# A change to a kernel

A Trainium2 kernel in raw Bass. Each change is traced through the code before it is run; then its result is given, and at the end why.

## The inputs

The reference program's inputs, by name, type and shape:

~~~text
x: float32 [16, 256, 512]
ctx_2048: float32 [16, 256, 512]
L0_attn_Wq: float32 [512, 512]
L0_attn_bq: float32 [512]
L0_attn_Wk: float32 [512, 512]
L0_attn_bk: float32 [512]
L0_attn_Wv: float32 [512, 512]
L0_attn_bv: float32 [512]
L0_attn_Wo: float32 [512, 512]
L0_attn_bo: float32 [512]
L0_attn_slopes: float32 [16]
L0_xattn_ssm_kernel: float32 [32, 512]
L0_xattn_D: float32 [32]
L0_ffn_router_gate: float32 [8, 512]
L0_ffn_expert_gate_up: float32 [8, 512, 512]
L0_ffn_expert_down: float32 [8, 256, 512]
~~~

## The kernel

This version passes the check below. Parts that the changes do not touch are left out, as marked.

~~~python
from contextlib import ExitStack
import concourse.bass as bass
from concourse import mybir
F32 = mybir.dt.float32
F32R = mybir.dt.float32r
BF16 = mybir.dt.bfloat16
I32 = mybir.dt.int32
U32 = mybir.dt.uint32
ALU = mybir.AluOpType
ACT = mybir.ActivationFunctionType
AX_X = mybir.AxisListType.X
P = 128
# ... lines 13 to 17 left out
def wait_apart(engine, semaphore, value, passed):
    engine.wait_ge(semaphore, value)
    engine.sem_inc(passed, 1)
# ... lines 21 to 33 left out
        last = pool.tensor_tensor(out, out, scratch, ALU.mult)
# ... lines 35 to 38 left out
def build_decoder(nc, x, ctx_t, wq_t, bq, wk_t, bk, wv_t, bv, wo_t, bo, slopes,
                  ssm_kernel, ssm_d, router_t, gate_up, down, out):
    B, T, E = x.shape
    H = slopes.shape[0]
    DH = E // H
    TT = T // P
    EC = E // P
    NT = B * TT
    HPC = P // DH
    Q_SCALE = DH ** -0.5
    SH = ssm_kernel.shape[0]
# ... lines 50 to 55 left out
    with ExitStack() as whole:
        def sem(name):
            return whole.enter_context(nc.semaphore(name))
        def sbuf(name, shape, dt=F32, scope=whole):
            return scope.enter_context(nc.sbuf_tensor(name, shape, dt))
        def psum(name, shape, scope):
            return scope.enter_context(nc.psum_tensor(name, shape, F32))
        passed = sem("passed")
# ... lines 64 to 84 left out
        kernel_pad = nc.dram_tensor("kernel_pad", [SH, P + E], F32)
# ... lines 86 to 93 left out
        with ExitStack() as scope:
            def sb(name, shape, dt=F32):
                return sbuf(name, shape, dt, scope)
            WEIGHT_BUFS = 2
            wq, wk, wv = [[sb(f"{name}_{part}", [P, EC, E], F32R) for part in ("hi", "lo")]
                          for name in ("wq", "wk", "wv")]
            xn_t = [sb(f"xn_t_{part}", [P, EC, T], F32R) for part in ("hi", "lo")]
            q_hi, q_lo, k_hi, k_lo = [sb(name, [P, EC, T], F32R) for name in ("q_hi", "q_lo", "k_hi", "k_lo")]
            x_in = [sb(f"x_in{i}", [P, TT, E]) for i in range(2)]
            xn = sb("xn", [P, TT, E])
            x1_stats_of = sb("x1_stats_of", [P, TT, 6])
            x1_moments_of = sb("x1_moments_of", [P, TT, 2])
            stats = sb("stats", [P, TT, 6])
            moments = sb("moments", [P, TT, 2])
            rstd = sb("rstd", [P, TT])
            x_mid = [sb(f"x_mid{i}", [P, TT, E]) for i in range(2)]
# ... lines 110 to 116 stand in the diff
            dist_neg = sb("dist_neg", [P, T + P])
            alibi = [sb(f"alibi{i}", [P, T + P]) for i in range(2)]
            kernel_row = sb("kernel_row", [SH, P + E])
            d_col = sb("d_col", [SH, 1])
            q_stack = sb("q_stack", [3 * DH, HPC, EC, T], F32R)
            k_stack = sb("k_stack", [3 * DH, HPC, EC, T], F32R)
            v = [sb(f"v{i}", [P, TT, E]) for i in range(2)]
# ... lines 124 to 136 left out
            o_norm = sb("o_norm", [P, HPC, T])
            o_t = [sb(f"o_t_{part}", [P, EC, T], F32R) for part in ("hi", "lo")]
# ... lines 139 to 148 left out
            small_load = sem("small_load")
            kernel_store = sem("kernel_store")
# ... lines 151 to 155 left out
            kernel_ready = sem("kernel_ready")
            stats_ready = sem("stats_ready")
            moments_ready = sem("moments_ready")
            rstd_ready = sem("rstd_ready")
            rstd_step = sem("rstd_step")
            xn_ready = sem("xn_ready")
            bias_added = sem("bias_added")
            xt_done = sem("xt_done")
            xt_kept = sem("xt_kept")
            q_done = sem("q_done")
            q_kept = sem("q_kept")
            k_done = sem("k_done")
            k_kept = sem("k_kept")
            v_done = sem("v_done")
            v_kept = sem("v_kept")
            inv_spread = sem("inv_spread")
            inv_kept = sem("inv_kept")
            inv_wide_ready = sem("inv_wide_ready")
            o_hi_kept = sem("o_hi_kept")
            o_lo_kept = sem("o_lo_kept")
            wo_done = sem("wo_done")
            x1_ready = sem("x1_ready")
            x1_stats = sem("x1_stats")
            x1_aggregated = sem("x1_aggregated")
            x1_moments = sem("x1_moments")
            x1_rstd_step = sem("x1_rstd_step")
            scores_ready = sem("scores_ready")
# ... lines 183 to 188 left out
            o_kept = sem("o_kept")
            def after(k, par):
                return (k, 1) if par == 0 else (k + 1, 0)
            def before(k, par):
                return (k, 0) if par == 1 else (k - 1, 1)
            def batch(k, par):
                return k * 2 + par
# ... lines 196 to 215 stand in the diff
                def load_x(k, par):
                    b = batch(k, par)
                    if not (isinstance(k, int) and k == 0):
                        sp.wait_ge(xn_ready, b * TT - TT)
                        sp.wait_ge(bias_added, b * TT - TT)
                    sp.dma_start(x_in[par][:], x_tiles[:, ds(b * TT, TT), :]).then_inc(x_load[par], 16)
                def store_x1(k, par):
                    b = batch(k, par)
                    sp.wait_ge(x1_ready, b * TT + TT)
                    sp.dma_start(x1_tiles[:, ds(b * TT, TT), :], x_mid[par][:]).then_inc(x1_stored[par], 16)
# ... lines 226 to 228 left out
                for src in (wq_t, wk_t, wv_t, wo_t):
                    for half in range(2):
                        if n >= WEIGHT_BUFS:
                            sp.wait_ge(w_ready, n + 1 - WEIGHT_BUFS)
                        if src is wo_t:
                            by_quad = src.rearrange("(c r d) f -> c d r f", c=EC, r=HPC)
                            for c in range(EC):
                                sp.dma_start(w_in[n % WEIGHT_BUFS][c * DH:c * DH + DH, :, :],
                                             by_quad[c][:, 2 * half:2 * half + 2, :]).then_inc(w_load[n % WEIGHT_BUFS], 16)
                        else:
                            sp.dma_start(w_in[n % WEIGHT_BUFS][:],
                                         src.rearrange("(h c p) f -> h p c f", h=2, p=P)[half])\
                                .then_inc(w_load[n % WEIGHT_BUFS], 16)
# ... lines 242 to 257 stand in the diff
                    sp.wait_ge(stack_load[r], B * STACK_LOADS)
                for par in range(2):
                    sp.wait_ge(x1_stored[par], GB // 2 * 16)
# ... lines 261 to 263 left out
                for par in range(2):
                    store_x1(B // 2 - 1, par)
                for par in range(2):
                    sp.wait_ge(x1_stored[par], B // 2 * 16)
                sp.wait_ge(kernel_store, 16)
            @block.gpsimd
            def _(pool):
# ... lines 271 to 275 left out
                pool.memset(kernel_row[:, 0:P], 0.0).then_inc(kernel_ready, 1)
# ... lines 277 to 279 left out
                def rstd_of(k, par):
                    wait_apart(pool, moments_ready, batch(k, par) * TT + TT, passed)
                    reciprocal_sqrt(pool, rstd[:], moments[:, :, 1], var_eps[:, 0:TT], newton[:, 0:TT], rstd_step,
# ... lines 283 to 313 stand in the diff
                    if not is_first(k, par):
                        wait_apart(pool, inv_spread, b * 2, passed)
                    for tt in range(TT):
# ... lines 317 to 332 stand in the diff
                reciprocal_sqrt(pool, all_rstd[:, 0:GT], all_moments[:, 0:GT, 1], var_eps[:, 0:GT], newton[:, 0:GT],
# ... lines 334 to 345 stand in the diff
                                last = pe.transpose(ps_proj[:, half, c * T + tt * P:c * T + tt * P + P],
# ... lines 347 to 356 stand in the diff
                    for e in range(EC):
                        for w_part, x_part in PARTS:
                            last = pe.matmul(ps_proj[:, half, c * T:c * T + T], w[w_part][:, e, f * P:f * P + P],
                                             xn_t[x_part][:, e, :], start=(e == 0 and w_part == x_part == 0),
                                             stop=(e == EC - 1 and w_part == 1))
                    if c == 1:
                        last.then_inc(done, 1)
                def token_rows(rows, w, tt, piece):
                    for e in (2 * piece, 2 * piece + 1):
                        for x_part, w_part in PARTS:
                            last = pe.matmul(ps_proj[:, tt, :], rows[x_part][:, e, tt * P:tt * P + P], w[w_part][:, e, :],
# ... lines 368 to 393 stand in the diff
                def scores(k, par, h):
                    b = batch(k, par)
                    r, c = h // EC, h % EC
                    if c == 0:
                        pe.wait_ge(stack_load[r], b * STACK_LOADS + STACK_LOADS)
                    if not is_first(k, par, h):
                        pe.wait_ge(max_ready, head(k, par, h) - 1)
# ... lines 401 to 403 left out
                    last.then_inc(scores_ready, 1)
                def probs_transposes(k, par, h):
                    pe.wait_ge(probs_ready, head(k, par, h) + 1)
# ... lines 407 to 413 left out
                def pv(k, par, r):
                    b = batch(k, par)
                    if r == 0:
                        pe.wait_ge(v_kept, b * TT + TT)
                    if r % 2 == 0 and not is_first(k, par):
                        pe.wait_ge(o_kept, b * 2 - 1 + r // 2)
                    for parity in range(2):
                        pe.wait_ge(probs_t_kept[parity], b * (H // 2) + (r + 1) * (HPC // 2))
                    for jt in range(TT):
                        for c in range(EC):
                            h = r * EC + c
                            features = slice(HEADS[h] * DH, HEADS[h] * DH + DH)
# ... lines 426 to 498 stand in the diff
                        f = 2 * half + c
                        dve.wait_ge(q_kept, n + (2 + c))
                        dve.scalar_tensor_tensor(q_lo[:, f, :], ps_proj[:, half, c * T:c * T + T], bq_col[:, f:f + 1],
                                                 q_hi[:, f, :], ALU.add, ALU.subtract).then_inc(q_kept, 1)
                def keep_k_lo(k, par, half):
                    n = batch(k, par) * (2 * EC) + half * 4
                    for c in range(2):
                        f = 2 * half + c
# ... lines 507 to 515 stand in the diff
                    dve.tensor_scalar(alibi[h % 2][:], dist_neg[:], slope_scaled[:, HEADS[h]:HEADS[h] + 1], None,
                                      ALU.mult).then_inc(alibi_ready, 1)
                def score_max(k, par, h):
                    g = head(k, par, h)
                    if not is_first(k, par, h):
                        dve.wait_ge(probs_ready, g - 1)
                    dve.wait_ge(alibi_ready, g + 1)
                    wait_apart(dve, scores_ready, g + 1, passed)
# ... lines 524 to 528 left out
                def keep_probs_t(k, par, h):
                    g = head(k, par, h)
                    dve.wait_ge(probs_t_ready, g + 1)
                    if not (is_first(k, par) and h < 2 * EC):
                        dve.wait_ge(pv_ready, quad(k, par, h // EC) - 1)
                    dve.tensor_copy(probs_t[h % (2 * HPC)][:], ps_probs_t[h % 2][:]).then_inc(probs_t_kept[h % 2], 1)
                def invert_sums(k, par):
                    b = batch(k, par)
                    dve.wait_ge(probs_ready, b * H + H)
                    dve.reciprocal(inv_sum[:], row_sum[par][:]).then_inc(inv_ready, 1)
                def normalise_o(k, par):
                    b = batch(k, par)
                    for half in range(2):
                        dve.wait_ge(pv_ready, b * HPC + 2 * half + 2)
                        dve.wait_ge(inv_kept, b * 2 + (half + 1))
# ... lines 544 to 576 stand in the diff
                            score_max(*nxt, 0)
                        if h + 2 < H:
# ... lines 579 to 611 stand in the diff
                def split_lo(n):
                    w, half = halves[n]
# ... lines 614 to 628 stand in the diff
                dve.wait_ge(alibi_step, 2)
                dve.tensor_tensor(dist_neg[:], dist_neg[:], dist[:], ALU.min).then_inc(alibi_step, 1)
                dve.tensor_scalar(slope_scaled[:], slope_row[:], 1 / Q_SCALE, None, ALU.mult).then_inc(alibi_step, 1)
                dve.tensor_tensor(kernel_row[:, P:P + 1], kernel_row[:, P:P + 1], d_col[:],
                                  ALU.add).then_inc(kernel_ready, 2)
                for half in range(2):
                    keep_q_lo(0, 0, half)
                split_lo(4)
# ... lines 637 to 644 stand in the diff
                head_alibi(0, 0, 0)
                head_alibi(0, 0, 1)
                score_max(0, 0, 0)
                dve.wait_ge(free_rows_store, 16)
                steps(dve, step)
                last = (B // 2 - 1, 1)
                if H - 1 in VECTOR_HEADS:
                    keep_probs_t(*last, H - 1)
                invert_sums(*last)
                normalise_o(*last)
# ... lines 655 to 670 stand in the diff
                        for r in range(HPC):
                            act.wait_ge(stack_load[r], batch(k, par) * STACK_LOADS)
                    if half:
                        act.wait_ge(q_kept, batch(k, par) * (2 * EC) + 4)
                    for c in range(2):
                        f = 2 * half + c
                        act.activation(q_hi[:, f, :], ps_proj[:, half, c * T:c * T + T], ACT.Identity,
                                       bias=bq_col[:, f:f + 1]).then_inc(q_kept, 1)
                def keep_k_hi(k, par, half):
                    act.wait_ge(k_done, batch(k, par) * 2 + (half + 1))
                    if half == 0 and not is_first(k, par):
                        for r in range(HPC):
                            act.wait_ge(stack_load[r], batch(k, par) * STACK_LOADS)
                    if half:
                        act.wait_ge(k_kept, batch(k, par) * (2 * EC) + 4)
                    for c in range(2):
                        f = 2 * half + c
                        act.activation(k_hi[:, f, :], ps_proj[:, half, c * T:c * T + T], ACT.Identity,
                                       bias=bk_col[:, f:f + 1]).then_inc(k_kept, 1)
                def exponentials(k, par, h):
# ... lines 691 to 694 left out
                    for tt in range(TT):
                        last = act.activation(probs[h % 2][:, tt, :], neg_scores[h % 2][:, tt, :], ACT.Exp,
                                              bias=neg_max[par][:, h, tt:tt + 1], scale=-1.0,
                                              accum_out=row_sum[par][:, tt, h:h + 1])
                    last.then_inc(probs_ready, 1)
                def keep_probs_t(k, par, h):
                    g = head(k, par, h)
                    act.wait_ge(probs_t_ready, g + 1)
                    if not (is_first(k, par) and h < 2 * EC):
                        act.wait_ge(pv_ready, quad(k, par, h // EC) - 1)
                    act.activation(probs_t[h % (2 * HPC)][:], ps_probs_t[h % 2][:], ACT.Copy).then_inc(probs_t_kept[h % 2], 1)
                def keep_inverses(k, par):
                    for half in range(2):
                        act.wait_ge(inv_spread, batch(k, par) * 2 + (half + 1))
# ... lines 709 to 719 stand in the diff
                            keep_probs_t(*prev, H - 1)
                        if h and h - 1 not in VECTOR_HEADS:
                            keep_probs_t(k, par, h - 1)
                        if h + 1 < H:
# ... lines 724 to 744 stand in the diff
                def split_hi(n):
                    w, half = halves[n]
                    act.wait_ge(w_load[n % WEIGHT_BUFS], n // WEIGHT_BUFS * 16 + (EC * 16 if w is wo else 16))
                    act.activation(w[0][:, 2 * half:2 * half + 2, :], w_in[n % WEIGHT_BUFS][:], ACT.Copy)\
# ... lines 749 to 764 stand in the diff
                act.wait_ge(w_ready, 8)
                act.wait_ge(free_rows_store, 16)
                act.wait_ge(alibi_step, 4)
                steps(act, step)
                if H - 1 not in VECTOR_HEADS:
                    keep_probs_t(B // 2 - 1, 1, H - 1)
                keep_inverses(B // 2 - 1, 1)
# ... lines 772 to 781 left out
            def sb(name, shape, dt=F32):
                return sbuf(name, shape, dt, scope)
# ... lines 784 to 861 left out
                def x_transposes(g, k, par):
                    n = k * 2 + (par + g * GB)
                    pe.wait_ge(c_xn, n * TT + TT)
                    pe.wait_ge(c_xt_kept, n + (1 - 2 + XT_START))
                    for c in range(EC):
                        for tt in range(TT):
                            last = pe.transpose(ps_y[par][:, c, tt * P:tt * P + P], xn_g[par][:, tt, c * P:c * P + P],
                                                ident[:])
                    last.then_inc(c_xt_done, 1)
# ... lines 871 to 920 left out
                def normalise(g, k, par):
                    n = k * 2 + (par + g * GB)
                    dve.wait_ge(c_xt_done, n + (1 - 2 + XT_DONE_START))
                    for tt in range(TT):
                        t = n * TT + tt
                        dve.tensor_scalar(xn_g[par][:, tt, :], row(x_res, t), all_moments[:, ds(t, 1), 0], all_rstd[:, ds(t, 1)],
                                          ALU.subtract, ALU.mult).then_inc(c_xn, 1)
# ... lines 928 to 987 left out
            def sb(name, shape, dt=F32):
                return sbuf(name, shape, dt, scope)
# ... lines 990 to 1539 left out
def kernel(x, ctx_2048, L0_attn_Wq, L0_attn_bq, L0_attn_Wk, L0_attn_bk, L0_attn_Wv, L0_attn_bv,
# ... lines 1541 to 1545 left out
    B, T, E = x.shape
# ... lines 1547 to 1570 left out
~~~

## The check

Each version is built for the chip and then run in the instruction-level simulator with its race detector on. The run must end, and the outputs must be finite and agree with the reference within bounds. A version can fail by a data race, a semaphore race, a deadlock, NaN or inf, wrong values, a read of memory that it has not written, or a refusal by the build. The simulator fills memory that was never written with NaN and refuses most reads of bytes that still belong to an earlier tile.

## Change 1, to the kernel above

~~~diff
--- before.py
+++ after.py
@@ -110,7 +110,7 @@
             wo = [sb(f"wo_{part}", [P, EC, E], F32R) for part in ("hi", "lo")]
             bq_col = sb("bq_col", [P, EC])
             bk_col = sb("bk_col", [P, EC])
-            bv_row = sb("bv_row", [P, E])
+            bv_col = sb("bv_col", [P, HPC])
             bo_row = sb("bo_row", [P, E])
             slope_row = sb("slope_row", [P, H])
             slope_scaled = sb("slope_scaled", [P, H])
@@ -196,20 +196,27 @@
             def head(k, par, h):
                 return k * (2 * H) + (par * H + h)
             HEADS = [c * HPC + r for r in range(HPC) for c in range(EC)]
-            INV_SLOT, NORM_SLOT = 1, 2
-            O_SLOTS, Q_SLOTS, K_SLOTS, V_SLOTS = (4, 5, 5, 6), (7, 8, 8, 9), (9, 10, 10, 11), (12, 13, 14, 15)
-            VECTOR_HEADS = (1, 5, 9, 13)
+            SPREAD_SLOT, NORM_SLOT, O_LO_SLOT = 1, 2, 4
+            Q_SLOTS, K_SLOTS, O_SLOTS, V_SLOTS = (3, 4, 5, 6), (7, 8, 9, 10), (11, 11, 12, 12), (13, 14, 14, 15)
+            X1_SLOTS = (13, 14)
+            BIAS_SLOT, STATS_SLOTS, RSTD_SLOT, XN_SLOTS = 1, (6, 7), 7, (11, 12)
+            VECTOR_HEADS = (2, 6, 15)
             STACK_LOADS = 6 * 16
+            SMALL_LOADS = 10
+            def after_next(k, par):
+                return k + 1, par
             def quad(k, par, r):
                 return batch(k, par) * HPC + r
             def is_first(k, par, h=0):
                 return isinstance(k, int) and k == 0 and par == 0 and h < 2
             def steps(eng, emit):
-                emit(0, 0, False, True)
-                with eng.Fori(0, B // 2 - 1) as k:
-                    emit(k, 1, True, True)
-                    emit(k + 1, 0, True, True)
-                emit(B // 2 - 1, 1, True, False)
+                emit(0, 0, False, True, True)
+                with eng.Fori(0, B // 2 - 2) as k:
+                    emit(k, 1, True, True, True)
+                    emit(k + 1, 0, True, True, True)
+                emit(B // 2 - 2, 1, True, True, True)
+                emit(B // 2 - 1, 0, True, True, False)
+                emit(B // 2 - 1, 1, True, False, False)
             block = scope.enter_context(nc.Block())
             @block.sync
             def _(sp):
@@ -242,16 +249,30 @@
                         n += 1
                 sp.wait_ge(free_row_step, 2)
                 sp.dma_start(row_table.rearrange("(p k) c -> p k c", p=P), free_rows[:]).then_inc(free_rows_store, 16)
-                load_x(1, 0)
-                load_x(1, 1)
-                sp.wait_ge(kernel_ready, 3)
-                sp.dma_start(kernel_pad[:, :], kernel_row[:]).then_inc(kernel_store, 16)
-                with sp.Fori(2, B // 2) as k:
-                    for par in range(2):
-                        store_x1(k - 2, par)
-                        load_x(k, par)
-                for par in range(2):
-                    store_x1(B // 2 - 2, par)
+                def stack(k, par, r, q_part):
+                    sp.wait_ge(q_kept if q_part else k_kept, batch(k, par) * (2 * EC) + 2 * EC)
+                    if not is_first(k, par):
+                        sp.wait_ge(scores_ready, head(k, par, r * EC) + EC - H)
+                    to, parts = (q_stack, (q_hi, q_lo, q_hi)) if q_part else (k_stack, (k_hi, k_hi, k_lo))
+                    for n, part in enumerate(parts):
+                        sp.dma_start(to[n * DH:n * DH + DH, r, :, :].bitcast(F32),
+                                     part[r * DH:r * DH + DH, :, :].bitcast(F32))\
+                            .then_inc(stack_load[r], 16)
+                STACK_ORDER = ((0, True), (1, True), (0, False), (1, False), (2, True), (2, False), (3, True), (3, False))
+                def step(k, par, has_before, has_after, has_after_next):
+                    if has_after_next:
+                        load_x(*after_next(k, par))
+                    if not has_before:
+                        sp.wait_ge(kernel_ready, 3)
+                        sp.dma_start(kernel_pad[:, :], kernel_row[:]).then_inc(kernel_store, 16)
+                    if has_after:
+                        for r, q_part in STACK_ORDER:
+                            stack(*after(k, par), r, q_part)
+                    if has_before and has_after:
+                        store_x1(*before(k, par))
+                for r, q_part in STACK_ORDER:
+                    stack(0, 0, r, q_part)
+                steps(sp, step)
                 sp.wait_ge(v_done, B * TT)
                 sp.wait_ge(bias_added, B * TT)
                 for r in range(HPC):
@@ -283,31 +304,16 @@
                                     batch(k, par) * RSTD_OPS, rstd_ready, passed)
                 def add_output_bias(k, par):
                     b = batch(k, par)
-                    pool.wait_ge(small_load, 16 * 7)
-                    wait_apart(pool, xn_ready, b * TT + TT, passed)
+                    pool.wait_ge(small_load, 16 * SMALL_LOADS)
+                    wait_apart(pool, x_load[par], k * 16 + 16, passed)
                     if not (isinstance(k, int) and k == 0):
                         wait_apart(pool, x1_stored[par], k * 16, passed)
                         wait_apart(pool, x1_stats, b * TT - TT, passed)
                     for tt in range(TT):
                         pool.tensor_tensor(x_mid[par][:, tt, :], x_in[par][:, tt, :], bo_row[:], ALU.add)\
                             .then_inc(bias_added, 1)
-                def stack(k, par, r, q_part):
-                    b = batch(k, par)
-                    wait_apart(pool, q_kept if q_part else k_kept, b * (2 * EC) + 2 * EC, passed)
-                    if not is_first(k, par):
-                        wait_apart(pool, scores_ready, head(k, par, r * EC) + EC - H, passed)
-                    to, parts = (q_stack, (q_hi, q_lo, q_hi)) if q_part else (k_stack, (k_hi, k_hi, k_lo))
-                    for n, part in enumerate(parts):
-                        pool.dma_start(to[n * DH:n * DH + DH, r, :, :], part[r * DH:r * DH + DH, :, :])\
-                            .then_inc(stack_load[r], 16)
-                STACK_ORDER = [(0, True), (1, True), (2, True), (0, False), (1, False), (2, False), (3, True), (3, False)]
-                STACK_SLOTS = (8, 9, 10, 11, 12, 13, 14, 15)
                 rstd_of(0, 0)
                 rstd_of(0, 1)
-                add_output_bias(0, 0)
-                for r in range(HPC):
-                    for q_part in (True, False):
-                        stack(0, 0, r, q_part)
                 def widen_inverses(k, par):
                     b = batch(k, par)
                     wait_apart(pool, inv_ready, b + 1, passed)
@@ -317,16 +323,14 @@
                         last = pool.tensor_copy(inv_wide[:, tt, :].rearrange("p (h d) -> p h d", d=DH),
                                                 inv_sum[:, tt, :].unsqueeze(2).to_broadcast([P, H, DH]))
                     last.then_inc(inv_wide_ready, 1)
-                def step(k, par, has_before, has_after):
+                def step(k, par, has_before, has_after, has_after_next):
                     for i in range(H):
                         if has_before and i == 0:
                             widen_inverses(*before(k, par))
-                        if has_before and has_after and i == 1:
-                            rstd_of(*after(k, par))
-                        if has_after and i == 7:
-                            add_output_bias(*after(k, par))
-                        if has_after and i in STACK_SLOTS:
-                            stack(*after(k, par), *STACK_ORDER[STACK_SLOTS.index(i)])
+                        if i == BIAS_SLOT:
+                            add_output_bias(k, par)
+                        if has_after_next and i == RSTD_SLOT:
+                            rstd_of(*after_next(k, par))
                 steps(pool, step)
                 widen_inverses(B // 2 - 1, 1)
                 pool.wait_ge(x1_moments, GB)
@@ -334,12 +338,12 @@
                                 x1_rstd_step, 0, x1_rstd, passed)
             @block.tensor
             def _(pe):
-                def x_transposes(k, par, bank_read, read):
+                def x_transposes(k, par):
                     b = batch(k, par)
                     pe.wait_ge(xn_ready, b * TT + TT)
                     for half in range(2):
-                        if bank_read is not None:
-                            pe.wait_ge(bank_read, read + half)
+                        if not is_first(k, par):
+                            pe.wait_ge(v_kept, b * TT - TT + half + 1)
                         for c in range(2):
                             for tt in range(TT):
                                 e = 2 * half + c
@@ -347,10 +351,12 @@
                                                     xn[:, tt, e * P:e * P + P], ident[:])
                         last.then_inc(xt_done, 1)
                 PARTS = ((0, 0), (0, 1), (1, 0))
-                def q_or_k(k, par, half, c, w, done):
+                def q_or_k(k, par, half, c, w, done, inverses_read):
                     b = batch(k, par)
                     if c == 0 and w is wq:
                         pe.wait_ge(xt_kept, b * 4 + 4)
+                        if inverses_read:
+                            pe.wait_ge(inv_kept, b * 2 - 4 + half + 1)
                     elif c == 0:
                         pe.wait_ge(q_kept, b * (2 * EC) + (4 * half + 4))
                     f = 2 * half + c
@@ -368,26 +374,32 @@
                                              start=(e == 0 and w_part == x_part == 0),
                                              stop=(e == EC - 1 and x_part == 1))
                     return last
-                def v_rows(k, par, tt, piece):
+                def v_rows(k, par, tt, piece, rows_added):
                     if piece == 0:
                         pe.wait_ge(k_kept, batch(k, par) * (2 * EC) + (4 * tt + 4))
+                        if rows_added:
+                            pe.wait_ge(x1_ready, batch(k, par) * TT - 2 * TT + tt + 1)
                     last = token_rows(xn_t, wv, tt, piece)
                     if piece == 1:
                         last.then_inc(v_done, 1)
-                def spread_inverses(k, par, v_read):
+                def spread_inverses(k, par, has_after_next):
                     pe.wait_ge(inv_wide_ready, batch(k, par) + 1)
                     for half in range(2):
-                        if v_read is not None:
-                            pe.wait_ge(v_kept, v_read + half)
+                        if has_after_next:
+                            pe.wait_ge(xt_kept, batch(k, par) * 4 + (2 * 4 + 2 * half + 2))
+                        else:
+                            pe.wait_ge(x1_ready, batch(k, par) * TT - TT + half + 1)
                         for c in range(2):
                             r = 2 * half + c
                             for tt in range(TT):
                                 last = pe.transpose(ps_proj[:, half, c * T + tt * P:c * T + tt * P + P],
                                                     inv_wide[:, tt, r * P:r * P + P], ident[:])
                         last.then_inc(inv_spread, 1)
-                def output_rows(k, par, tt, piece):
+                def output_rows(k, par, tt, piece, keys_after):
                     if piece == 0:
-                        pe.wait_ge(o_lo_kept, batch(k, par) * 2 + 2)
+                        pe.wait_ge(o_lo_kept, batch(k, par) * 2 * EC // 2 + EC)
+                        if keys_after:
+                            pe.wait_ge(k_kept, batch(k, par) * (2 * EC) + 4 * EC + (4 * tt + 4))
                     last = token_rows(o_t, wo, tt, piece)
                     if piece == 1:
                         last.then_inc(wo_done, 1)
@@ -426,73 +438,68 @@
                             last = pe.matmul(ps_o[c * DH:c * DH + DH, r, :], v[par][:, jt, features],
                                              probs_t[h % (2 * HPC)][:, jt, :], start=(jt == 0), stop=(jt == TT - 1))
                     last.then_inc(pv_ready, 1)
-                def step(k, par, has_before, has_after):
+                def step(k, par, has_before, has_after, has_after_next):
                     b, prev, nxt = batch(k, par), before(k, par), after(k, par)
                     for h in range(H):
                         if h + 2 < H:
                             scores(k, par, h + 2)
                         elif has_after:
                             scores(*nxt, h + 2 - H)
-                        if has_before and h == INV_SLOT:
-                            spread_inverses(*prev, b * TT + 1)
-                        for n, slot in enumerate(O_SLOTS):
-                            if has_before and h == slot:
-                                output_rows(*prev, n // 2, n % 2)
-                        if has_after and h == O_SLOTS[-1]:
-                            if has_before:
-                                x_transposes(*nxt, x1_ready, b * TT - TT + 1)
-                            else:
-                                x_transposes(*nxt, v_kept, 1)
-                        if has_after:
-                            for n in range(4):
-                                if h == Q_SLOTS[n]:
-                                    q_or_k(*nxt, n // 2, n % 2, wq, q_done)
-                                if h == K_SLOTS[n]:
-                                    q_or_k(*nxt, n // 2, n % 2, wk, k_done)
-                                if h == V_SLOTS[n]:
-                                    v_rows(*nxt, n // 2, n % 2)
+                        if has_after and h == 0:
+                            x_transposes(*nxt)
+                        if has_before and h == SPREAD_SLOT:
+                            spread_inverses(*prev, has_after)
+                        for n in range(4):
+                            if has_after and h == Q_SLOTS[n]:
+                                q_or_k(*nxt, n // 2, n % 2, wq, q_done, has_before)
+                            if has_after and h == K_SLOTS[n]:
+                                q_or_k(*nxt, n // 2, n % 2, wk, k_done, False)
+                            if has_before and h == O_SLOTS[n]:
+                                output_rows(*prev, n // 2, n % 2, has_after)
+                            if has_after and h == V_SLOTS[n]:
+                                v_rows(*nxt, n // 2, n % 2, has_before)
                         probs_transposes(k, par, h)
                         if h and h % EC == 0:
                             pv(k, par, h // EC - 1)
                         elif h == 0 and has_before:
                             pv(*prev, HPC - 1)
                 pe.wait_ge(consts, 2)
-                x_transposes(0, 0, None, 0)
+                x_transposes(0, 0)
                 for w, done, halves in ((wq, q_done, 2), (wk, k_done, 4)):
                     pe.wait_ge(w_ready, halves)
                     for n in range(4):
-                        q_or_k(0, 0, n // 2, n % 2, w, done)
+                        q_or_k(0, 0, n // 2, n % 2, w, done, False)
                 pe.wait_ge(w_ready, 6)
                 for n in range(4):
-                    v_rows(0, 0, n // 2, n % 2)
+                    v_rows(0, 0, n // 2, n % 2, False)
                 pe.wait_ge(w_ready, 8)
                 scores(0, 0, 0)
                 scores(0, 0, 1)
                 steps(pe, step)
                 pv(B // 2 - 1, 1, HPC - 1)
-                spread_inverses(B // 2 - 1, 1, None)
+                spread_inverses(B // 2 - 1, 1, False)
                 for n in range(4):
-                    output_rows(B // 2 - 1, 1, n // 2, n % 2)
+                    output_rows(B // 2 - 1, 1, n // 2, n % 2, False)
             @block.vector
             def _(dve):
-                def token_stats(k, par):
+                def token_stats(k, par, tt):
                     dve.wait_ge(x_load[par], k * 16 + 16)
-                    for tt in range(TT):
-                        dve.bn_stats(stats[:, tt, :], x_in[par][:, tt, :]).then_inc(stats_ready, 1)
-                def token_moments(k, par):
+                    dve.bn_stats(stats[:, tt, :], x_in[par][:, tt, :]).then_inc(stats_ready, 1)
+                    if tt == 0:
+                        return
                     wait_apart(dve, stats_ready, batch(k, par) * TT + TT, passed)
-                    for tt in range(TT):
-                        dve.bn_aggr(moments[:, tt, :], stats[:, tt, :]).then_inc(moments_ready, 1)
+                    for t in range(TT):
+                        dve.bn_aggr(moments[:, t, :], stats[:, t, :]).then_inc(moments_ready, 1)
                 def normalise(k, par, tt):
                     dve.wait_ge(rstd_ready, batch(k, par) + 1)
                     dve.tensor_scalar(xn[:, tt, :], x_in[par][:, tt, :], moments[:, tt, 0:1], rstd[:, tt:tt + 1],
                                       ALU.subtract, ALU.mult).then_inc(xn_ready, 1)
-                def keep_t_lo(k, par, to, kept):
+                def keep_t_lo(k, par):
                     for half in range(2):
-                        dve.wait_ge(kept, batch(k, par) * 4 + (2 * half + 1))
-                        dve.tensor_tensor(to[1][:, 2 * half:2 * half + 2, :],
+                        dve.wait_ge(xt_kept, batch(k, par) * 4 + (2 * half + 1))
+                        dve.tensor_tensor(xn_t[1][:, 2 * half:2 * half + 2, :],
                                           ps_proj[:, half, :].rearrange("p (c t) -> p c t", t=T),
-                                          to[0][:, 2 * half:2 * half + 2, :], ALU.subtract).then_inc(kept, 1)
+                                          xn_t[0][:, 2 * half:2 * half + 2, :], ALU.subtract).then_inc(xt_kept, 1)
                 def keep_q_lo(k, par, half):
                     n = batch(k, par) * (2 * EC) + half * 4
                     for c in range(2):
@@ -507,9 +514,6 @@
                         dve.wait_ge(k_kept, n + (2 + c))
                         dve.scalar_tensor_tensor(k_lo[:, f, :], ps_proj[:, half, c * T:c * T + T], bk_col[:, f:f + 1],
                                                  k_hi[:, f, :], ALU.add, ALU.subtract).then_inc(k_kept, 1)
-                def keep_v(k, par, tt):
-                    dve.wait_ge(v_done, batch(k, par) * TT + (tt + 1))
-                    dve.tensor_tensor(v[par][:, tt, :], ps_proj[:, tt, :], bv_row[:], ALU.add).then_inc(v_kept, 1)
                 def head_alibi(k, par, h):
                     if not is_first(k, par, h):
                         dve.wait_ge(max_ready, head(k, par, h) - 1)
@@ -544,33 +548,30 @@
                         dve.tensor_tensor(o_norm[:, 2 * half:2 * half + 2, :], ps_o[:, 2 * half:2 * half + 2, :],
                                           inv_b[:, 2 * half:2 * half + 2, :], ALU.mult).then_inc(o_kept, 1)
                 def keep_o_lo(k, par):
-                    for half in range(2):
-                        dve.wait_ge(o_hi_kept, batch(k, par) * 2 + (half + 1))
-                        dve.tensor_tensor(o_t[1][:, 2 * half:2 * half + 2, :], o_norm[:, 2 * half:2 * half + 2, :],
-                                          o_t[0][:, 2 * half:2 * half + 2, :], ALU.subtract).then_inc(o_lo_kept, 1)
+                    for r in range(HPC):
+                        dve.wait_ge(o_hi_kept, batch(k, par) * HPC + (r + 1))
+                        dve.scalar_tensor_tensor(o_t[1][:, r, :], o_norm[:, r, :], bv_col[:, r:r + 1], o_t[0][:, r, :],
+                                                 ALU.add, ALU.subtract).then_inc(o_lo_kept, 1)
                 def add_attention(k, par, tt):
                     b = batch(k, par)
                     dve.wait_ge(wo_done, b * TT + (tt + 1))
                     dve.wait_ge(bias_added, b * TT + TT)
                     dve.tensor_tensor(x_mid[par][:, tt, :], ps_proj[:, tt, :], x_mid[par][:, tt, :],
                                       ALU.add).then_inc(x1_ready, 1)
-                def x1_statistics(k, par):
+                def x1_statistics(k, par, tt):
                     b = batch(k, par)
-                    dve.wait_ge(x1_ready, b * TT + TT)
-                    for tt in range(TT):
-                        dve.bn_stats(x1_stats_of[:, tt, :], x_mid[par][:, tt, :]).then_inc(x1_stats, 1)
+                    dve.wait_ge(x1_ready, b * TT + (tt + 1))
+                    dve.bn_stats(x1_stats_of[:, tt, :], x_mid[par][:, tt, :]).then_inc(x1_stats, 1)
+                    if tt == 0:
+                        return
                     wait_apart(dve, x1_stats, b * TT + TT, passed)
-                    for tt in range(TT):
-                        dve.bn_aggr(x1_moments_of[:, tt, :], x1_stats_of[:, tt, :]).then_inc(x1_aggregated, 1)
+                    for t in range(TT):
+                        dve.bn_aggr(x1_moments_of[:, t, :], x1_stats_of[:, t, :]).then_inc(x1_aggregated, 1)
                     dve.wait_ge(x1_aggregated, b * TT + TT)
                     dve.tensor_copy(all_moments[:, ds(b * TT, TT), :], x1_moments_of[:]).then_inc(x1_moments, 1)
-                def step(k, par, has_before, has_after):
+                def step(k, par, has_before, has_after, has_after_next):
                     prev, nxt = before(k, par), after(k, par)
                     for h in range(H):
-                        if h == 0 and has_before and H - 1 in VECTOR_HEADS:
-                            keep_probs_t(*prev, H - 1)
-                        if h and h - 1 in VECTOR_HEADS:
-                            keep_probs_t(k, par, h - 1)
                         if h + 1 < H:
                             score_max(k, par, h + 1)
                         elif has_after:
@@ -579,33 +580,33 @@
                             head_alibi(k, par, h + 2)
                         elif has_after:
                             head_alibi(*nxt, h + 2 - H)
+                        if h == 0 and has_before and H - 1 in VECTOR_HEADS:
+                            keep_probs_t(*prev, H - 1)
+                        if h and h - 1 in VECTOR_HEADS:
+                            keep_probs_t(k, par, h - 1)
                         if has_before and h == 0:
                             invert_sums(*prev)
                         if has_before and h == NORM_SLOT:
                             normalise_o(*prev)
-                        if has_before and h == NORM_SLOT + 1:
+                        if has_before and h == O_LO_SLOT:
                             keep_o_lo(*prev)
-                        if has_before and h in (O_SLOTS[1], O_SLOTS[3]):
-                            add_attention(*prev, O_SLOTS.index(h) // 2)
-                        if has_before and h == O_SLOTS[3] + 1:
-                            x1_statistics(*prev)
-                        if has_after:
-                            if h == 0 and has_before:
-                                token_stats(*nxt)
-                                token_moments(*nxt)
-                            if h in (2, 3):
-                                normalise(*nxt, h - 2)
-                            if h == O_SLOTS[-1]:
-                                keep_t_lo(*nxt, xn_t, xt_kept)
-                            for half in range(2):
-                                if h == Q_SLOTS[2 * half + 1]:
-                                    keep_q_lo(*nxt, half)
-                                if h == K_SLOTS[2 * half + 1]:
-                                    keep_k_lo(*nxt, half)
-                                if h == V_SLOTS[2 * half + 1]:
-                                    keep_v(*nxt, half)
-                token_stats(0, 0)
-                token_moments(0, 0)
+                        if has_after and h == 1:
+                            keep_t_lo(*nxt)
+                        for half in range(2):
+                            if has_before and h == X1_SLOTS[half]:
+                                add_attention(*prev, half)
+                            if has_after and h == Q_SLOTS[2 * half + 1] + 1:
+                                keep_q_lo(*nxt, half)
+                            if has_after and h == K_SLOTS[2 * half + 1] + 1:
+                                keep_k_lo(*nxt, half)
+                            if has_before and h == X1_SLOTS[half]:
+                                x1_statistics(*prev, half)
+                            if has_after_next and h == STATS_SLOTS[half]:
+                                token_stats(*after_next(k, par), half)
+                            if has_after_next and h == XN_SLOTS[half]:
+                                normalise(*after_next(k, par), half)
+                for tt in range(TT):
+                    token_stats(0, 0, tt)
                 for tt in range(TT):
                     normalise(0, 0, tt)
                 halves = [(w, half) for w in (wq, wk, wv, wo) for half in range(2)]
@@ -614,15 +615,17 @@
                     dve.wait_ge(w_hi_ready, n + 1)
                     dve.tensor_tensor(w[1][:, 2 * half:2 * half + 2, :], w_in[n % WEIGHT_BUFS][:],
                                       w[0][:, 2 * half:2 * half + 2, :], ALU.subtract).then_inc(w_ready, 1)
-                token_stats(0, 1)
-                token_moments(0, 1)
+                for tt in range(TT):
+                    token_stats(0, 1, tt)
                 split_lo(0)
                 split_lo(1)
-                keep_t_lo(0, 0, xn_t, xt_kept)
+                keep_t_lo(0, 0)
+                for tt in range(TT):
+                    normalise(0, 1, tt)
                 split_lo(2)
                 split_lo(3)
                 dve.wait_ge(consts, 3)
-                dve.wait_ge(small_load, 16 * 7)
+                dve.wait_ge(small_load, 16 * SMALL_LOADS)
                 dve.tensor_copy(dist[:], dist_i[:]).then_inc(alibi_step, 1)
                 dve.wait_ge(alibi_step, 1)
                 dve.tensor_scalar(dist_neg[:], dist[:], -1.0, None, ALU.mult).then_inc(alibi_step, 1)
@@ -637,8 +640,6 @@
                 split_lo(5)
                 for half in range(2):
                     keep_k_lo(0, 0, half)
-                for tt in range(TT):
-                    keep_v(0, 0, tt)
                 split_lo(6)
                 split_lo(7)
                 dve.wait_ge(alibi_step, 4)
@@ -655,16 +656,19 @@
                 keep_o_lo(*last)
                 for tt in range(TT):
                     add_attention(*last, tt)
-                x1_statistics(*last)
+                    x1_statistics(*last, tt)
             @block.scalar
             def _(act):
-                def keep_t_hi(k, par, to, done, kept):
+                def keep_t_hi(k, par):
                     for half in range(2):
-                        act.wait_ge(done, batch(k, par) * 2 + (half + 1))
+                        act.wait_ge(xt_done, batch(k, par) * 2 + (half + 1))
                         if half:
-                            act.wait_ge(kept, batch(k, par) * 4 + 2)
-                        act.activation(to[0][:, 2 * half:2 * half + 2, :], ps_proj[:, half, :], ACT.Copy)\
-                            .then_inc(kept, 1)
+                            act.wait_ge(xt_kept, batch(k, par) * 4 + 2)
+                        act.activation(xn_t[0][:, 2 * half:2 * half + 2, :], ps_proj[:, half, :], ACT.Copy)\
+                            .then_inc(xt_kept, 1)
+                def keep_v(k, par, tt):
+                    act.wait_ge(v_done, batch(k, par) * TT + (tt + 1))
+                    act.activation(v[par][:, tt, :], ps_proj[:, tt, :], ACT.Copy).then_inc(v_kept, 1)
                 def keep_q_hi(k, par, half):
                     act.wait_ge(q_done, batch(k, par) * 2 + (half + 1))
                     if half == 0 and not is_first(k, par):
@@ -709,11 +713,11 @@
                         act.activation(inv_b[:, 2 * half:2 * half + 2, :], ps_proj[:, half, :], ACT.Copy)\
                             .then_inc(inv_kept, 1)
                 def keep_o_hi(k, par):
-                    for half in range(2):
-                        act.wait_ge(o_kept, batch(k, par) * 2 + (half + 1))
-                        act.activation(o_t[0][:, 2 * half:2 * half + 2, :], o_norm[:, 2 * half:2 * half + 2, :], ACT.Copy)\
+                    for r in range(HPC):
+                        act.wait_ge(o_kept, batch(k, par) * 2 + (r // 2 + 1))
+                        act.activation(o_t[0][:, r, :], o_norm[:, r, :], ACT.Identity, bias=bv_col[:, r:r + 1])\
                             .then_inc(o_hi_kept, 1)
-                def step(k, par, has_before, has_after):
+                def step(k, par, has_before, has_after, has_after_next):
                     prev, nxt = before(k, par), after(k, par)
                     for h in range(H):
                         if h == 0 and has_before and H - 1 not in VECTOR_HEADS:
@@ -724,21 +728,27 @@
                             exponentials(k, par, h + 1)
                         elif has_after:
                             exponentials(*nxt, 0)
-                        if has_before and h == INV_SLOT:
+                        if has_before and h == SPREAD_SLOT:
                             keep_inverses(*prev)
                         if has_before and h == NORM_SLOT:
                             keep_o_hi(*prev)
-                        if has_after and h == O_SLOTS[-1]:
-                            keep_t_hi(*nxt, xn_t, xt_done, xt_kept)
+                        if has_after and h == 0:
+                            keep_t_hi(*nxt)
                         for half in range(2):
+                            if has_after and h == V_SLOTS[2 * half + 1]:
+                                keep_v(*nxt, half)
                             if has_after and h == Q_SLOTS[2 * half + 1]:
                                 keep_q_hi(*nxt, half)
                             if has_after and h == K_SLOTS[2 * half + 1]:
                                 keep_k_hi(*nxt, half)
                 for dst, src in ((bq_col, bq), (bk_col, bk)):
                     act.dma_start(dst[:], src).then_inc(small_load, 16)
-                for dst, src in ((bv_row, bv), (bo_row, bo), (slope_row, slopes)):
+                for dst, src in ((bo_row, bo), (slope_row, slopes)):
                     act.dma_start(dst[:], src.partition_broadcast(P)).then_inc(small_load, 16)
+                by_quad = bv.rearrange("(c r d) -> c d r", c=EC, r=HPC)
+                for c in range(EC):
+                    act.dma_start(bv_col[c * DH:c * DH + DH, :], by_quad[c], allow_slow_non_contiguous=True)\
+                        .then_inc(small_load, 16)
                 act.dma_start(d_col[:], ssm_d.rearrange("(h o) -> h o", o=1)).then_inc(small_load, 16)
                 act.dma_start(kernel_row[:, P:], ssm_kernel).then_inc(small_load, 16)
                 halves = [(w, half) for w in (wq, wk, wv, wo) for half in range(2)]
@@ -749,16 +759,18 @@
                         .then_inc(w_hi_ready, 1)
                 split_hi(0)
                 split_hi(1)
-                keep_t_hi(0, 0, xn_t, xt_done, xt_kept)
+                keep_t_hi(0, 0)
                 split_hi(2)
                 split_hi(3)
-                act.wait_ge(small_load, 16 * 7)
+                act.wait_ge(small_load, 16 * SMALL_LOADS)
                 for half in range(2):
                     keep_q_hi(0, 0, half)
                 split_hi(4)
                 split_hi(5)
                 for half in range(2):
                     keep_k_hi(0, 0, half)
+                for tt in range(TT):
+                    keep_v(0, 0, tt)
                 split_hi(6)
                 split_hi(7)
                 exponentials(0, 0, 0)
~~~

### Trace

1. Hunks in order.
 - SBUF: `bv_row` [P, E] becomes `bv_col` [P, HPC].
 - Slots: new tables, `VECTOR_HEADS = (2, 6, 15)`, `SMALL_LOADS = 10`, `after_next`; `steps` peels one more trip and passes five arguments.
 - SP: takes over the stacking DMAs (bitcast to F32), `load_x` two batches ahead, `store_x1`.
 - Pool: loses `stack`; `add_output_bias` waits on `x_load`; `rstd_of` runs one step earlier.
 - PE: `ps_proj` turns are reordered as x transposes, inverses, q, k, output rows, v, with new waits on `v_kept`, `xt_kept`, `x1_ready`, `inv_kept`, `k_kept`.
 - DVE: stats are split per tile, `keep_o_lo` adds `bv_col`, `keep_v` goes away, heads are reordered.
 - ACT: gets `keep_v`; `keep_o_hi` adds the bias; four `bv_col` loads are added.

2. Small loads and `bv_col`. The DMAs are bq, bk, bo, slopes, four for bv, d and the kernel row: 10, so 160 matches the waits. Partition c*32+d, column r holds feature (c*4+r)*32+d, the layout in which `pv` writes `ps_o[c*DH:...]`. Since `o_norm` is divided by the row sums, adding bv there equals adding it to v. ACT and DVE wait for 160 before first use. The count and values close.

3. `steps`. Step 0, then steps 1 to B-4 in the loop, then B-3, B-2, B-1. `has_after_next` is last true at B-3, whose target is B-1. Every batch is covered once.

4. Input ring. For step b, `load_x` of b+2 waits `xn_ready` and `bias_added` >= 2(b+2)-2 = 2b+2, meaning batch b is normalised and biased; that is the batch leaving `x_in[par]`. Pool's bias for b needs `x1_stored[par]` at k*16, the store of b-2, issued in SP step b-1. Step 0 loads batch 2 after 2 increments, supplied by pool slot 1. No cycle appears. Could `xn` be overwritten while transposed? `normalise` of b+2 is at DVE slots 11 and 12; DVE passed `keep_t_lo` at slot 1, whose `xt_kept` comes from ACT after `xt_done`. Closed.

5. Stacks on SP. For nxt = b+1, r = 0 the wait is scores_ready >= 16b+4, and k_kept is complete at DVE slot 11. PE needs `stack_load[0]` at slot 14. r = 3 needs 16b+16, issued at PE slot 13. Six DMAs of 16 give 96 = `STACK_LOADS`. The Trainium skill's DMA page keeps casts, and any float32r destination, on GpSimd; the `.bitcast(F32)` on both sides makes these plain copies, which SP may issue.

6. Could ACT and DVE block at slots 0 and 1? ACT's `keep_t_hi` second half waits for DVE's first `keep_t_lo` at slot 1. DVE gets there needing scores(2), issued by PE at slot 0 before the transposes, and head 15's transposed probabilities, made at PE slot 15 of the previous step. ACT resumes afterwards. Q at 3 to 6, K at 7 to 10, with DVE one slot later, matches each `q_kept` and `k_kept` threshold.

7. `ps_proj` turns in a middle step, b with nxt = b+1 and prev = b-1.
 - Transposes: `v_kept` >= 2(b+1)-2+half+1 = 2b+half+1, v of batch b read. Right.
 - Inverses: `xt_kept` >= 4(b-1)+8+2*half+2 = 4(b+1)+2*half+2. Right.
 - q: `inv_kept` >= 2(b+1)-4+half+1 = 2(b-1)+half+1. Right.
 - Output rows: `k_kept` >= 8(b-1)+16+4*tt+4 = 8(b+1)+4*tt+4. Right.
 - v: `x1_ready` >= 2(b+1)-4+tt+1 = 2(b-1)+tt+1. Right.
 `v[par]` itself: ACT writes at slots 14 and 15; ACT's `keep_o_hi` at slot 2 followed `o_kept`, hence the last `pv` of that buffer. Closed.

8. `ps_proj` turn in the last step, b = B-1, `has_after` False. No x transposes run. The bank's preceding users are `v_rows` of batch B-1, PE slots 13 to 15 of step B-2, read by ACT: `act.activation(v[par][:, tt, :], ps_proj[:, tt, :], ACT.Copy)` at slots 14 and 15. The next PE write is `spread_inverses(*prev, has_after)` at slot 1, which takes the else arm: `pe.wait_ge(x1_ready, batch(k, par) * TT - TT + half + 1)`. With prev = B-2 that is 2(B-3)+half+1, output rows of B-3, read before these v rows were even written. The removed code waited `v_kept, v_read + half`, with `v_read = b * TT + 1`. Does another line order PE after ACT's `keep_v`?

9. Chains into PE before that spread. ACT at slot 15 of step B-2 runs `keep_probs_t` for head 14, `exponentials(*nxt, 0)`, then `keep_v(*nxt, 1)`. PE at slot 0 waits `probs_ready` for head 0: it follows `keep_v(*nxt, 0)` of slot 14, since ScalarE is strict FIFO, but precedes `keep_v(*nxt, 1)`. So half 0 has an order, half 1 not yet.
 - `pv(*prev, 3)`: its `v_kept` wait is only for r == 0; `probs_t_kept` needs head 14 (earlier on ACT) and head 15, which is now DVE's (`VECTOR_HEADS` contains 15).
 - `scores(3)`: `max_ready` through head 1; that `score_max` waits `probs_ready` >= 16(B-1), older than head 0.
 - `inv_wide_ready`: pool from `inv_ready`, DVE's `invert_sums`, waiting `probs_ready` >= 16(B-1), again older.
 - `exponentials` of head 1, the first ACT increment after `keep_v(*nxt, 1)`, is needed by PE only at `probs_transposes(1)`, after the spread in slot 1.
 Nothing printed orders the transposes into `ps_proj[:, 1]` after ACT's read of it. The left-out lines inside scores, score_max and probs_transposes sit amid code the diff does not change and name no visible `v_kept` wait.

10. The tail call `spread_inverses(B // 2 - 1, 1, False)` follows output rows of B-2; there `x1_ready` >= 2(B-2)+half+1 is the correct reader. The else arm fits the tail and not the last step.

11. Remaining: `o_lo_kept` at `batch * 2 * EC // 2 + EC` equals 4 per batch, as incremented; whether a register expression accepts `//` is not shown. Moving the increments of `probs_t_kept` between engines keeps two producers on one semaphore; the PSUM reuse waits lie in left-out lines.

12. Weighing: schedules and counts close everywhere except half 1 in the last step, where a PE write and an ACT read share PSUM bytes with no order. The PSUM skill page treats such an overlap of two engines in a bank as a collision. The copy would usually finish early, so the values may be right, but a race detector should report the unordered pair. The forecast is a data race, with a builder refusal a distant second.

Verdict before the run: it fails with a data race (chance of passing: 14 in 100).

### Result

The version failed with a data race.

~~~text
PsumBankConflict: PSUM bank conflict (core 0): PE WRITE(ps_proj) and the earlier Activation READ(ps_proj) both use PSUM bank 7, partitions 0-31, and nothing orders them: the earlier instruction is Activation instruction #971 and engine PE is only synchronized with Activation instructions through #970.
Prior Instruction I-5696 : ACT Activation wait:S[v_done]>=32 out=[dt.float32@v1_set+512:[[1024, 128], [1, 512]]] in=[dt.float32@ps_proj_set+512:[[1024, 128], [1, 512]], 0, 1, 0] func=ActivationFunctionType.Copy  update:S[v_kept]++1
Current Instruction I-3110 :  PE Matmult wait:S[x1_ready]>=28 out=[dt.float32@ps_proj_set+512:[[1024, 128], [1, 128]]] in=[dt.float32@ident_set:[[128, 128], [1, 128]], dt.float32@inv_wide_set+256:[[1024, 128], [1, 128]]] start_tensor_calc=True stop_tensor_calc=True is_transpose=True tile_size=(128, 128) tile_position=(0, 0) 
~~~

## Trying a fix

Steps 8 and 9 found it. The #971 read of +512, which bumps v_kept, is `keep_v` half 1, after v_done 32 (B = 16); the PE transpose behind x1_ready 28 is the last step's spread, half 1. That call needs v_kept 32; the tail call keeps x1_ready.

~~~diff
--- before.py
+++ after.py
@@ -449,4 +449,6 @@
                             x_transposes(*nxt)
                         if has_before and h == SPREAD_SLOT:
+                            if not has_after:
+                                pe.wait_ge(v_kept, b * TT + TT)
                             spread_inverses(*prev, has_after)
                         for n in range(4):
~~~

In the last step the added wait is v_kept >= 15 * 2 + 2 = 32, which counts both ACT copies of batch 15 before either half is overwritten. Those copies need only PE work of slots 13 to 15 one step earlier, so no cycle appears, and `pv` waits for the same count at slot 4. Output rows follow through inv_kept and o_lo_kept. The remaining risk is a second fault in the last step, the tail or the later phases. Chance of passing: 86 in 100.

The patched version passed the check.

The pass confirms that a `v_kept` wait before the last step's spread closes the race; the version was not run on a chip. It orders a little too much: half 0 needs 31, yet waits for 32, which gives up the overlap with ACT's half 1 copy. A per-half wait inside `spread_inverses` would also do. "need only PE work of slots 13 to 15" is false: `exponentials(*nxt, 0)` stands before the second copy and needs DVE's `score_max`.

## Why change 1 failed

The rule is that a PE write into a PSUM bank has to be ordered after another engine's earlier read of that bank in the same 32-partition quadrant. Here the write also replaces the very bytes that ACT has to read. Before the change, `v_kept, v_read + half` with `v_read = b * TT + 1` did this for the spread. The PSUM page of the Trainium skill says that the hardware does not arbitrate: an overlapping access raises `PSUM_COLLISION` and can return wrong data, so a run on a chip can go wrong if the two overlap in time. It also goes wrong, with no collision, if the write lands before ACT has read the v rows.

The trace in hindsight. Steps 8 and 9 decided it, and the thresholds recounted in steps 7, 8 and 10 hold.

Step 11 is false in part: "keeps two producers on one semaphore". The old heads (1, 5, 9, 13) were all odd, so `probs_t_kept[0]` had ACT alone; with heads 2 and 6 it gains DVE as a second producer. The patched version keeps this and passed.

Step 9 leaned on left-out lines in the score code; the message settles that none of them helped. The `//` doubt of step 11 is settled: the kernel built and ran. Step 5 passed over the dropped `wait_apart` on the stack waits; the patched version keeps the plain `sp.wait_ge` there and passed the check.

To carry over. When users of a shared PSUM bank are reordered, find for every peeled first and last step which reader directly precedes each write, and check that the write is ordered after that reader, by a wait on its semaphore or through a chain of other waits. A wait that is right for the steady state or the tail need not give that order.
